# A change to a kernel

A Trainium2 kernel in raw Bass. Each change is traced through the code before it is run; then its result is given, and at the end why.

## The inputs

From the reference program:

~~~python
kernel_name = 'mk_conv_preact_d2_conv_nchw768_9aa759'
~~~

The reference program's inputs, by name, type and shape:

~~~text
x: float32 [2, 768, 64, 64]
L0_conv_in_proj_w: float32 [1536, 768]
L0_conv_conv_w: float32 [1536, 1, 3, 3]
L0_conv_conv_b: float32 [1536]
L0_conv_x_proj_w: float32 [56, 1536]
L0_conv_dt_w: float32 [1, 1536, 48]
L0_conv_dt_b: float32 [1, 1536]
L0_conv_A_log: float32 [1, 1536, 4]
L0_conv_D_param: float32 [1, 1536]
L0_conv_ln_g: float32 [1536]
L0_conv_ln_b: float32 [1536]
L0_conv_out_proj_w: float32 [768, 1536]
L1_conv_w1: float32 [2, 32, 24, 96]
L1_conv_b1: float32 [2, 32, 96]
L1_conv_w2: float32 [2, 32, 96, 24]
L1_conv_b2: float32 [2, 32, 24]
~~~

## The kernel

This version passes the check below. Parts that the changes do not touch are left out, as marked.

~~~python
from contextlib import ExitStack
import numpy as np
import concourse.bass as bass
from concourse import mybir
F32 = mybir.dt.float32
ALU = mybir.AluOpType
ACT = mybir.ActivationFunctionType
AX = mybir.AxisListType
P = 128
NB, C, H, W = 2, 768, 64, 64
L = H * W
DI = 2 * C
NS = 4
RANK = C // 16
KT = C // P
# ... lines 16 to 18 left out
T = ROWS * W
NCH = H // ROWS
TT = T // P
XR = RANK + 2 * NS
ONE = 64
NG = 32
GC = C // NG
BP = NG // 2
PC = 2 * GC
HID = 4 * GC
HM = 4 * HID // P
KW = 8
# ... lines 31 to 39 left out
CH2 = C // 2
class Bufs:
    pass
def setup_stage(nc, d, k):
    with ExitStack() as ctx:
        def sb(name, shape):
            return ctx.enter_context(nc.sbuf_tensor(name, shape, F32))
        def sem(name):
            return ctx.enter_context(nc.semaphore(name))
        NX = 4
        xbuf = sb("setup_x", [P, NX, L])
        group = sb("setup_group", [P, KT, C])
        stats = sb("setup_stats", [P, L // 512, 6])
        agg = sb("setup_agg", [P, KT, NB, 2])
        moments = sb("setup_moments", [P, KT, NB, 2])
# ... lines 55 to 59 left out
        gsum = sb("setup_gsum", [P, C])
        gmean = sb("setup_gmean", [P, KT * NB])
        gvar = sb("setup_gvar", [P, KT * NB])
        gsq = sb("setup_gsq", [P, KT * NB])
# ... lines 64 to 67 left out
        w_in = sem("setup_w_in")
# ... lines 69 to 71 left out
        chain = sem("setup_chain")
# ... lines 73 to 80 left out
        tiles = [(b, t) for b in range(NB) for t in range(KT)]
        @block.sync
        def _(sp):
            for n, (b, t) in enumerate(tiles):
# ... lines 85 to 87 left out
            sp.wait_ge(w_in, 16 * 10)
        @block.scalar
        def _(act):
# ... lines 91 to 100 left out
            act.dma_start(k.w_out[:, :, 0:CH2], wo[:, :, 0:CH2]).then_inc(wo_in, 16)
            act.dma_start(k.w_out[:, :, CH2 + 1:C + 1], wo[:, :, CH2:C]).then_inc(wo_in, 16)
            act.wait_ge(x_used, len(tiles) - NX)
            act.dma_start(group[:, :, :], d.group).then_inc(group_in, 16)
            act.dma_start(k.w_in[:, :, :], d.w_in.rearrange("(t p) m -> p t m", p=P)).then_inc(w_in, 16)
            act.dma_start(k.w_x[:, :, :], d.w_x.rearrange("(t p) m -> p t m", p=P)).then_inc(w_in, 16)
            act.dma_start(k.w_dt[0:RANK, :], d.w_dt).then_inc(w_in, 16)
            act.dma_start(k.w_dt[ONE:ONE + 1, :], d.dt_b).then_inc(w_in, 16)
            act.dma_start(k.w_dt[RANK:ONE, :], d.zeros).then_inc(w_in, 16)
            act.dma_start(k.conv_b[:, :], d.conv_b).then_inc(w_in, 16)
            act.dma_start(k.d_par[:, :], d.d_par).then_inc(w_in, 16)
            act.dma_start(k.f_w[:, :], d.f_w).then_inc(w_in, 16)
            act.dma_start(k.mask[:, :], d.mask).then_inc(w_in, 16)
            act.dma_start(k.xd[RANK:ONE, :], d.zeros[:, 0:T]).then_inc(w_in, 16)
# ... lines 115 to 119 left out
        def _(dve):
            steps = [0]
            def link(ins):
                steps[0] += 1
                ins.then_inc(chain, 1)
                dve.wait_ge(chain, steps[0])
            def moments_of(some):
                for n in some:
# ... lines 128 to 136 left out
            def halves(t):
                return [k.w_out[:, t, j * (CH2 + 1):j * (CH2 + 1) + CH2] for j in range(2)]
            dve.memset(k.xd[ONE:ONE + 1, :], 1.0)
            dve.memset(k.one[:, :], 1.0)
            dve.memset(k.w_out[:, :, CH2:CH2 + 1], 1.0)
# ... lines 142 to 145 left out
            for t in range(DT):
                dve.tensor_scalar(spread[:, 0, t, :], spread[:, 0, t, :], lnb[:, t:t + 1], None, ALU.mult)
                last = dve.tensor_scalar(spread[:, 1, t, :], spread[:, 1, t, :], lng[:, t:t + 1], 1.0 / DI, ALU.mult, ALU.mult)
            last.then_inc(spread_ok, 1)
            moments_of(range(3, 6))
            for n, (p, j, (dy, dx)) in enumerate(DIAGS):
                dve.tensor_scalar(k.conv_diag[:, n, :], ident[:, :],
                                  k.conv_w[:, 2 * p + j, 3 * dy + dx:3 * dy + dx + 1], None, ALU.mult)
# ... lines 154 to 156 left out
            link(dve.tensor_tensor(moments[:, :, :, 1], mean, mean, ALU.mult))
# ... lines 158 to 160 left out
            dve.tensor_copy(k.bv[:, :].rearrange("p (j c) -> p j c", j=2), ps_bv[:, :, 0:CH2])
            link(dve.tensor_copy(gsum[:, :].rearrange("p (j c) -> p j c", j=2), ps_g[:, :, 0:CH2]))
            for t in range(DT):
                for j, half in enumerate(halves(t)):
                    last = dve.scalar_tensor_tensor(half, half, lng[:, t:t + 1], gsum[:, j * CH2:(j + 1) * CH2],
                                                    ALU.mult, ALU.subtract)
            link(last)
            dve.wait_ge(grouped, 1)
            both = ps_group[:, 0:KT * NB * 2].rearrange("p (t b m) -> p (t b) m", b=NB, m=2)
            link(dve.tensor_copy(gmean[:, :], both[:, :, 0]))
            link(dve.tensor_tensor(gsq[:, :], gmean[:, :], gmean[:, :], ALU.mult))
# ... lines 172 to 174 left out
            dve.tensor_scalar(k.a_neg[:, :], k.a_neg[:, :], -1.0, None, ALU.mult)
# ... lines 176 to 178 left out
            dve.scalar_tensor_tensor(nb, gmean[:, :], -1.0, rs, ALU.mult, ALU.mult)
        @block.tensor
        def _(pe):
            pe.wait_ge(spread_ok, 2)
            pe.wait_ge(wo_in, 16 * 2)
            for m, ps in enumerate((ps_bv, ps_g)):
                for t in range(DT):
                    for j in range(2):
                        last = pe.matmul(ps[:, j, 0:CH2], spread[:, m, t, :], k.w_out[:, t, j * (CH2 + 1):j * (CH2 + 1) + CH2],
# ... lines 188 to 191 left out
            n = NB * 2
# ... lines 193 to 198 left out
class Chunk:
    def __init__(self, c, b=None, i=None, odd=None):
# ... lines 201 to 204 left out
        fixed = isinstance(c, int)
        self.fixed = fixed
        self.there = not fixed or 1 <= c <= NB * NCH
        self.first = fixed and self.there and self.i == 0
        self.last = fixed and self.there and self.i == NCH - 1
        self.rows = ROWS - 1 if self.last else ROWS
    def __add__(self, n):
        if self.fixed:
            return Chunk(self.c + n)
        return Chunk(self.c + n, self.b, self.i + n, (self.odd + n) % 2)
def chunk_loop(engine, body):
    for b in range(NB):
# ... lines 217 to 224 left out
def scan_stage(nc, d, k):
    with ExitStack() as ctx:
# ... lines 227 to 230 left out
        def sem(name):
            return ctx.enter_context(nc.semaphore(name))
# ... lines 233 to 238 left out
        xn = sb("xn", [P, KT, T])
# ... lines 240 to 251 left out
        xt = sb("xt", [P, TT, C])
        side = sb("side", [P, TT, C])
        row0 = sb("row0", [P, DT, W])
        ln = sb("ln", [P, 4, TT])
        ps_o = pb("ps_o", [P, TT, 2, 512])
        ps_i = pb("ps_i", [P, 512])
        ps_d = pb("ps_d", [P, 512])
        ps_x = pb("ps_x", [P, 512])
# ... lines 260 to 266 left out
        xp_done, xd_ready, bc_out, bc_in = sem("xp_done"), sem("xd_ready"), sem("bc_out"), [sem("b_in"), sem("c_in")]
# ... lines 268 to 273 left out
        xb_ready, z_ready, zsq_ready, zst_done, zst_kept = sem("xb_ready"), sem("z_ready"), sem("zsq_ready"), sem("zst_done"), sem("zst_kept")
        f1_done, f1_ready = sem("f1_done"), sem("f1_ready")
        z1_out = sem("z1_out")
        turn = sem("turn")
        per_chunk = [
            (in_done, NP), (xs_ready, NP), (xs_moved, NP), (centre_done, PE_PAIR), (u_ready, NP), (dt_done, NP),
            (abs_done, NP), (exp_done, NP), (q_ready, NP), (delta_ready, NP), (du_ready, NP), (da_ready, NP),
            (dbu_ready, NP), (scan_done, NP), (carry_kept, NP), (yc_done, NP), (half_done, NP), (sum_done, NP),
            (y_ready, NP), (y_used, NP), (ysq_ready, NP), (tap_done, TAPPED), (conv_done, 2), (skip_ready, NP), (conv_taken, 1), (bc_out, 16), (bc_in[0], 16), (bc_in[1], 16),
            (z_ready, TT), (zsq_ready, TT), (zst_done, TT), (f1_done, TT), (f1_ready, TT),
            (ln_step, 3), (var_ready, 1), (log_ready, 1), (rstd_ready, 1), (zst_kept, 1),
            (x_normed, 1), (xp_done, 1), (xd_ready, 1), (xb_ready, 1),
            (x_in, 16), (xt_in, 16), (z1_out, 32),
        ]
        block = ctx.enter_context(nc.Block())
        x_chunks = d.x[:, :, W:W + L].rearrange("b (t p) (i n) -> b i p t n", p=P, n=T)
# ... lines 290 to 295 stand in the diff
                if ch.c > 1 if ch.fixed else True:
                    sp.wait_ge(in_done, NP * ch.c)
                    sp.sem_inc(turn, 1)
                sp.dma_start(xn[:, :, :], x_chunks[ch.b, ch.i]).then_inc(x_in, 16)
            def load_x0(b):
                sp.dma_start(x0[:, :, :], d.x[b, :, 0:W].rearrange("(t p) w -> p t w", p=P)).then_inc(x0_in, 16)
            def spread_bc(ch):
                sp.wait_ge(xd_ready, ch.c + 1)
                sp.sem_inc(turn, 1)
                for part in bc_in:
                    sp.wait_ge(part, 16 * ch.c)
                    sp.sem_inc(turn, 1)
                sp.dma_start(d.bc.rearrange("o (n t) -> (o n) t", t=T), k.xd[RANK:XR, :]).then_inc(bc_out, 16)
                sp.wait_ge(bc_out, 16 * (ch.c + 1))
                sp.sem_inc(turn, 1)
                for m, used in enumerate((dbu_ready, yc_done)):
                    sp.wait_ge(used, NP * ch.c)
                    sp.sem_inc(turn, 1)
                    sp.dma_start(bc[:, m, :, :].rearrange("p n t -> p (n t)"),
                                 d.bc[:, m * NS * T:(m + 1) * NS * T].to_broadcast([P, NS * T])).then_inc(bc_in[m], 16)
            def store(ch):
                sp.wait_ge(f1_ready, TT * ch.c + TT)
                sp.sem_inc(turn, 1)
                for h in range(2):
                    sp.dma_start(z1_chunks[ch.b, ch.i, h], side[h * W:(h + 1) * W, :, :]).then_inc(z1_out, 16)
            def body(ch):
# ... lines 322 to 326 left out
                sp.wait_ge(zsq_ready, TT * ch.c)
                sp.sem_inc(turn, 1)
                sp.wait_ge(f1_done, TT * ch.c)
                sp.sem_inc(turn, 1)
                sp.dma_start(xt[:, :, :], xt_chunks[ch.c - 1]).then_inc(xt_in, 16)
# ... lines 332 to 341 left out
            store(END)
            sp.wait_ge(z1_out, 32 * (END.c + 1))
        @block.tensor
        def _(pe):
            def in_proj(ch, p):
# ... lines 347 to 350 left out
                for j in range(2):
                    m = (2 * p + j) * P
                    for t in range(KT):
                        last = pe.matmul(ps_i[:, j * T:j * T + n], k.w_in[:, t, m:m + P], xn[:, t, 0:n],
                                         start=(t == 0), stop=(t == KT - 1))
                last.then_inc(in_done, 1)
            def first_row(b, part):
                n = ROW_PARTS.index((b, part))
                pe.wait_ge(x0_normed, b + 1)
                if part.start:
                    pe.wait_ge(row0_ready, n)
                for j, m in enumerate(part):
                    for t in range(KT):
                        last = pe.matmul(ps_x[:, j * W:(j + 1) * W], k.w_in[:, t, m * P:(m + 1) * P], x0[:, t, :],
                                         start=(t == 0), stop=(t == KT - 1))
                last.then_inc(in0_done, 1)
            def convolve(ch, p):
                if p == SHARED:
                    pe.wait_ge(xd_ready, ch.c)
                    if not ch.fixed or ch.c > 2:
                        pe.wait_ge(zst_kept, ch.c - 2)
                    if ch.fixed and ch.c == 1:
# ... lines 373 to 380 left out
                for j in range(2):
                    out = ps_x[:, j * T:(j + 1) * T].rearrange("p (r w) -> p r w", w=W)
# ... lines 383 to 388 left out
            def x_proj(ch, p):
# ... lines 390 to 394 left out
                for j in range(2):
                    t = 2 * p + j
                    last = pe.matmul(ps_x[0:XR, 0:T], k.w_x[:, t, :], u[:, ch.odd, t, :], start=(t == 0), stop=(t == DT - 1))
# ... lines 398 to 408 left out
            def out_proj(ch, p, beside=None):
                pe.wait_ge(y_ready, NP * ch.c + p + 1)
                if p == 0:
                    pe.wait_ge(f1_ready, TT * ch.c)
                    pe.wait_ge(var_ready, ch.c)
                pe.wait_ge(ysq_ready, NP * ch.c + p + 1)
                for j in range(2):
                    t = 2 * p + j
                    for tt in range(TT):
                        cut = slice(tt * P, (tt + 1) * P)
                        lhs = y[:, p % RING, j, cut]
                        pe.matmul(ps_o[:, tt, 0, 0:CH2 + 1], lhs, k.w_out[:, t, 0:CH2 + 1],
                                  start=(t == 0), stop=(t == DT - 1))
                        if beside is not None:
                            result_sums(beside, 2 * j + tt)
                        pe.matmul(ps_o[:, tt, 1, 0:CH2], lhs, k.w_out[:, t, CH2 + 1:C + 1],
                                  start=(t == 0), stop=(t == DT - 1))
                        last = pe.matmul(ps_y[:, tt:tt + 1], ysq[:, p % 2, j, cut], k.one[:, :],
                                         start=(t == 0 and tt == 0), stop=(t == DT - 1), skip_group_check=True)
                last.then_inc(y_used, 1)
            def transform(ch, tt):
                pe.wait_ge(z_ready, TT * ch.c + tt + 1)
                for j in range(2):
                    last = pe.matmul(ps_o[:, tt, j, 0:CH2], k.f_w[:, :], xt[:, tt, j * CH2:(j + 1) * CH2],
                                     start=True, stop=True)
                last.then_inc(f1_done, 1)
            def result_sums(ch, part):
                if part == 0:
                    pe.wait_ge(xd_ready, (ch + 2).c + 1 if (ch + 2).there else END.c + 1)
                tt, half = part // 2, part % 2
# ... lines 439 to 445 stand in the diff
            def body(ch):
                prev, nxt, far = ch + -1, ch + 1, ch + 2
                def project(p):
                    if far.there:
                        in_proj(far, p)
                if prev.there:
                    out_proj(prev, NP - 1)
                step(ch, 2)
                project(0)
                if nxt.there:
                    convolve(nxt, SHARED)
                project(1)
# ... lines 458 to 460 left out
                if prev.there:
                    for tt in range(TT):
                        transform(prev, tt)
# ... lines 464 to 469 left out
                if (ch + 3).first:
                    pe.wait_ge(conv_taken, nxt.c + 1)
                    for b, part in ROW_PARTS[NP:]:
                        first_row(b, part)
# ... lines 474 to 485 left out
            one, two = Chunk(1), Chunk(2)
            for p in range(NP):
                first_row(*ROW_PARTS[p])
                in_proj(one, p)
            for p in (SHARED, PE_PAIR):
                convolve(one, p)
            for p in range(3):
                in_proj(two, p)
            for p in range(NP):
                x_proj(one, p)
            step(one, 0)
            for p in range(3, NP):
                in_proj(two, p)
            step(one, 1)
            chunk_loop(pe, body)
            out_proj(END, NP - 1)
            for tt in range(TT):
                transform(END, tt)
            pe.wait_ge(zst_kept, END.c)
            for part in range(4):
                result_sums(END, part)
        @block.scalar
        def _(act):
            def norm(ch):
                act.wait_ge(x_in, 16 * (ch.c + 1))
                for t in range(KT):
                    last = act.activation(xn[:, t, :], xn[:, t, :], ACT.Identity,
# ... lines 513 to 520 left out
            def take_row(b, part):
                act.wait_ge(in0_done, ROW_PARTS.index((b, part)) + 1)
                act.activation(row0[:, part.start:part.stop, :], ps_x[:, 0:len(part) * W].rearrange("p (m w) -> p m w", w=W),
# ... lines 524 to 540 left out
            def centre(ch, p):
                if not ch.fixed or ch.c > 1:
# ... lines 543 to 547 left out
                for j in range(2):
                    t = 2 * p + j
                    if p in PE_TAPS:
                        last = act.activation(u[:, ch.odd, t, :], ps_x[:, j * T:(j + 1) * T], ACT.Identity, bias=k.conv_b[:, t:t + 1])
# ... lines 552 to 564 left out
            def take_xd(ch):
# ... lines 566 to 568 left out
                act.activation(k.xd[0:XR, :], ps_x[0:XR, 0:T], ACT.Copy).then_inc(xd_ready, 1)
# ... lines 570 to 588 left out
                act.wait_ge(du_ready, NP * ch.c + p + 1)
                for j in range(2):
                    t = 2 * p + j
                    last = act.activation(u[:, ch.odd, t, :], u[:, ch.odd, t, :], ACT.Copy, scale=k.d_par[:, t:t + 1])
                last.then_inc(skip_ready, 1)
            def square(ch, p):
                act.wait_ge(y_ready, NP * ch.c + p + 1)
                act.wait_ge(y_used, NP * ch.c + p - 1)
                act.activation(ysq[:, p % 2, :, :], y[:, p % RING, :, :], ACT.Square).then_inc(ysq_ready, 1)
            def inverse_deviation(ch):
                act.wait_ge(var_ready, ch.c + 1)
                act.activation(ln[:, 3, :], ln[:, 2, :], ACT.Ln).then_inc(log_ready, 1)
                act.wait_ge(log_ready, ch.c + 1)
# ... lines 602 to 609 stand in the diff
                act.activation(side[:, tt, :].rearrange("p (j c) -> p j c", j=2), ps_o[:, tt, :, 0:CH2],
                               ACT.Copy).then_inc(f1_ready, 1)
            def body(ch):
                prev, nxt, far = ch + -1, ch + 1, ch + 2
                if nxt.there:
                    take_xs(nxt, 5)
                if prev.there:
                    square(prev, 5)
                times_d(ch, 0)
                if far.there:
                    norm(far)
                act.preload_act_table_set("natural_log_exp_and_others")
                decay(ch, 1)
                log_part(ch, 2)
                for p in range(1, 4):
# ... lines 625 to 632 left out
                    if p == 2:
                        if nxt.there:
                            centre(nxt, PE_PAIR)
                        if prev.there:
                            for tt in range(TT):
                                take_transform(prev, tt)
# ... lines 639 to 641 left out
                    if p == 3 and prev.there:
                        for tt in range(TT):
                            square_result(prev, tt)
# ... lines 645 to 647 left out
                    if (ch + 3).first and p == 3:
                        for b, part in ROW_PARTS[NP:]:
                            take_row(b, part)
# ... lines 651 to 669 left out
            one, two = Chunk(1), Chunk(2)
            norm_row(0)
            norm(one)
            for p in range(NP):
                take_row(*ROW_PARTS[p])
                take_xs(one, p)
                if p < SHARED:
                    centre(one, p)
            norm(two)
            for p in (SHARED, PE_PAIR):
                centre(one, p)
            for p in range(2):
                take_xs(two, p)
                centre(two, p)
            silu(one)
            take_xd(one)
            log_part(one, 0)
            act.wait_ge(carry_zero, 1)
            decay(one, 0)
            for p in range(2, NP - 1):
                take_xs(two, p)
                if p < SHARED:
                    centre(two, p)
            log_part(one, 1)
            chunk_loop(act, body)
# ... lines 695 to 703 stand in the diff
                dve.wait_ge(centre_done, PE_PAIR * ch.c + p + 1)
                if ch.first:
                    dve.wait_ge(xs_zero, 2 * NP * ch.b + p + 1)
                if ch.last:
                    dve.wait_ge(xs_zero, 2 * NP * ch.b + NP + p + 1)
                base = TAPPED * ch.c + TAP_END[p] - 2 * len(DVE_TAPS[p])
                for n, (dy, dx) in enumerate(DVE_TAPS[p]):
                    for j in range(2):
                        t = 2 * p + j
                        if n:
                            dve.wait_ge(tap_done, base + 2 * n - 1 + j)
                        a, e = max(0, 1 - dx), W - max(0, dx - 1)
                        out = u[:, ch.odd, t, :].rearrange("p (r w) -> p r w", w=W)[:, :, a:e]
                        dve.scalar_tensor_tensor(out, xs[:, t, dy:dy + ROWS, a + dx - 1:e + dx - 1],
                                                 k.conv_w[:, t, 3 * dy + dx:3 * dy + dx + 1], out,
                                                 ALU.mult, ALU.add).then_inc(tap_done, 1)
# ... lines 720 to 725 left out
            def times_u(ch, p):
# ... lines 727 to 729 left out
                dve.tensor_tensor(du[:, :, :], delta[:, :, :], u[:, ch.odd, 2 * p:2 * p + 2, :], ALU.mult).then_inc(du_ready, 1)
            def first_state(ch, p):
                dve.tensor_copy(st[:, :, :, 0], carry[:, 2 * p:2 * p + 2, :])
            def inflow(ch, p):
# ... lines 734 to 737 left out
                dve.tensor_tensor(st[:, :, :, 1:T + 1], du[:, :, None, :].to_broadcast([P, 2, NS, T]),
                                  bc[:, 0:1, :, :].to_broadcast([P, 2, NS, T]), ALU.mult).then_inc(dbu_ready, 1)
            def scan(ch, p):
# ... lines 741 to 744 left out
                dve.tensor_tensor_scan(states, da[:, :, :, :].rearrange("p j n t -> p (j n t)"), states, 0.0,
                                       ALU.mult, ALU.add).then_inc(scan_done, 1)
# ... lines 747 to 750 left out
            def times_c(ch, p):
# ... lines 752 to 755 left out
                dve.tensor_tensor(v, v, bc[:, 1:2, :, :].to_broadcast([P, 2, NS, T]), ALU.mult).then_inc(yc_done, 1)
# ... lines 757 to 770 left out
            def layer_norm(ch):
# ... lines 772 to 775 left out
                dve.tensor_scalar(mean, ps_o[:, :, 0, CH2], 1.0 / DI, None, ALU.mult).then_inc(ln_step, 1)
                dve.wait_ge(ln_step, n + 1)
                dve.tensor_tensor(sq, mean, mean, ALU.mult).then_inc(ln_step, 1)
                dve.wait_ge(ln_step, n + 2)
                dve.scalar_tensor_tensor(var, ps_y[:, 0:TT], 1.0 / DI, sq, ALU.mult, ALU.subtract).then_inc(ln_step, 1)
                dve.wait_ge(ln_step, n + 3)
                dve.tensor_scalar(var, var, 0.0, LN_EPS, ALU.max, ALU.add).then_inc(var_ready, 1)
            def result(ch):
                dve.wait_ge(rstd_ready, ch.c + 1)
                dve.wait_ge(xb_ready, ch.c + 1)
                for tt in range(TT):
                    tile = xt[:, tt, :].rearrange("p (j c) -> p j c", j=2)
                    dve.scalar_tensor_tensor(tile, ps_o[:, tt, :, 0:CH2], ln[:, 3, tt:tt + 1], tile,
                                             ALU.mult, ALU.add).then_inc(z_ready, 1)
            def keep_sums(ch):
                dve.wait_ge(zst_done, TT * ch.c + TT)
                dve.wait_ge(zst_kept, ch.c)
                dve.tensor_tensor(k.sums[:, ch.b, :], k.sums[:, ch.b, :], ps_x[:, 0:KT], ALU.add).then_inc(zst_kept, 1)
# ... lines 794 to 824 left out
            one, two = Chunk(1), Chunk(2)
# ... lines 826 to 829 left out
            for p in range(PE_PAIR):
                convolve(one, p)
            for p in range(2):
                convolve(two, p)
            softplus(one, 0)
            times_u(one, 0)
            first_state(one, 0)
            inflow(one, 0)
            chunk_loop(dve, body)
            layer_norm(END)
            result(END)
            keep_sums(END)
        @block.gpsimd
        def _(pool):
            for s, n in per_chunk:
                pool.sem_inc(s, n)
# ... lines 846 to 856 left out
            def body(ch):
# ... lines 858 to 860 left out
                for tt in range(TT):
                    last = pool.tensor_tensor(xt[:, tt, :], xt[:, tt, :], k.bv[:, :], ALU.add)
# ... lines 863 to 865 left out
def mlp_stage(nc, d, k):
    with ExitStack() as ctx:
# ... lines 868 to 871 left out
        def sem(name):
            return ctx.enter_context(nc.semaphore(name))
        PAD = 16
        NPOS = KW * H
        QC = C // 4
        UNITS = 16
        zt = sb("zt", [P, 2, KW, C + PAD])
        zt0 = sb("zt0", [P, C + PAD])
        w1 = sb("mlp_w1", [P, BP, HM * P])
        w2 = sb("mlp_w2", [P, BP, HM, 2 * PC])
        b1 = sb("mlp_b1", [P, BP, HM])
        b2 = sb("mlp_b2", [P, BP, 2 * PC])
        f_h = sb("f_h", [P, 3, 2, H])
        i_h = sb("i_h", [P, P])
        spec = sb("spec", [P, 2, NPOS])
        hid = sb("hid", [P, 2, HM, NPOS])
        val = sb("val", [P, 2, KW // 2, 2 * PC])
        clip = sb("clip", [P, 2, KW // 2, 2 * PC])
        shr = sb("shr", [P, KW // 2, 2, C])
        inv = sb("inv", [P, KW, C])
        cols = sb("cols", [P, KW, C])
        member = sb("member", [P, KT, NG])
        ones = sb("mlp_ones", [H, P])
        gm = sb("gm", [P, NB, NG])
        gv = sb("gv", [P, NB, NG])
        gt = sb("gt", [P, NB, NG])
        pick = sb("pick", [P, NB, BP])
        scale = sb("scale", [P, NB, BP])
        shift = sb("shift", [P, NB, BP])
        now = sb("now", [P, 2, BP])
        ps_f = pb("ps_f", [P, 2, 512])
# ... lines 903 to 911 stand in the diff
        v_done, val_ready, clip_ready, shr_ready = sem("v_done"), sem("val_ready"), sem("clip_ready"), sem("shr_ready")
        inv_in = [sem(f"inv_in{quarter}") for quarter in range(4)]
        c_done, cols_ready = sem("c_done"), sem("cols_ready")
        z2_out = [sem(f"z2_out{quarter}") for quarter in range(4)]
        res_in = [sem(f"res_in{quarter}") for quarter in range(4)]
        now_ok = sem("now_ok")
        turn = sem("m_turn")
        per_step = [(f_done, BP), (spec_ready, BP), (h_done, HM * BP), (hid_act, 2 * BP), (hid_dve, BP), (v_done, BP),
                    (val_ready, BP), (clip_ready, BP), (shr_ready, BP), (c_done, UNITS),
                    (cols_ready, UNITS)] + [(s, 64) for s in inv_in] + [(s, 32) for s in z2_out] + [(s, 16) for s in res_in]
        block = ctx.enter_context(nc.Block())
        z1_tiles = d.z1.rearrange("b (t r) h c -> b t (r h) c", r=2)
        z2_cols = d.z2.rearrange("b h (t r) c -> b r h t c", r=2)
        PER = NST + 1
        def images(engine, step, end=None):
            with engine.Fori(0, NB) as b:
# ... lines 928 to 937 left out
        def _(sp):
            def hold(sem_, value):
                sp.wait_ge(sem_, value)
                sp.sem_inc(turn, 1)
            for b in range(NB):
                sp.dma_start(inv[0:H, b, :], d.z1[b, 0]).then_inc(zero_in, 16)
            sp.dma_start(member[:, :, :], d.member).then_inc(table_in, 16)
            sp.dma_start(f_h[:, :, :, :], d.f_h).then_inc(table_in, 16)
            sp.dma_start(i_h[:, :], d.i_h).then_inc(table_in, 16)
            def load(b, t):
                sp.dma_start(zt[:, t % 2, :, 0:C], z1_tiles[b, t * KW:(t + 1) * KW].rearrange("t p c -> p t c")
                             ).then_inc(z_in[t % 2], 16)
            def store(b, n, t, quarter):
                part = slice(quarter * QC, (quarter + 1) * QC)
                hold(cols_ready, UNITS * (n + 2) + UNITS // 4 * (quarter + 1))
                if t < NST:
                    for r in range(2):
                        sp.dma_start(z2_cols[b, r, :, t * KW:(t + 1) * KW, part],
                                     cols[r * H:(r + 1) * H, :, part]).then_inc(z2_out[quarter], 16)
                else:
                    hold(z2_out[quarter], 32 * (n + 2))
                    sp.dma_start(d.z2[b, :, 0:2, part], cols[0:H, 0:2, part]).then_inc(z2_out[quarter], 32)
            def residual(b, n, t, quarter):
                part = slice(quarter * QC, (quarter + 1) * QC)
                hold(z2_out[quarter], 32 * (n + 2))
                if t < NST:
                    sp.dma_start(cols[:, :, part], z1_tiles[b, t * KW:(t + 1) * KW, :, part].rearrange("t p c -> p t c")
                                 ).then_inc(res_in[quarter], 16)
                else:
                    sp.dma_start(cols[0:H, 0:2, part], d.z1[b, 0:2, :, part].rearrange("q h c -> h q c")
                                 ).then_inc(res_in[quarter], 16)
            def step(b, n, t):
                m = width_of(t)
# ... lines 971 to 978 stand in the diff
                    if t:
                        store(b, n - 1, t - 1, quarter)
                    hold(c_done, UNITS * (n + 1) + UNITS // 4 * (quarter + 1))
                    hold(shr_ready, BP * (n + 2) + 4 * quarter + 4)
                    part = slice(quarter * QC, (quarter + 1) * QC)
                    for f in range(2):
                        for r in range(2):
                            sp.dma_start(inv[r * H:(r + 1) * H, f:m:2, part],
                                         shr[f * H:(f + 1) * H, 0:m // 2, r, part]).then_inc(inv_in[quarter], 16)
                residual(b, n, t, 3)
                if t + 2 < NST:
                    hold(f_done, BP * (n + 3))
                    load(b, t + 2)
            def end(b, n):
                for quarter in range(4):
                    store(b, n, NST, quarter)
            images(sp, step, end)
            for quarter in range(4):
                sp.wait_ge(z2_out[quarter], 32 * (NB * PER + 2))
        @block.gpsimd
        def _(pool):
            for s, n in per_step:
# ... lines 1001 to 1006 stand in the diff
            for b in range(NB):
                for t in range(KT):
                    pe.matmul(ps_c[:, b * NG:(b + 1) * NG], k.sums[:, b, t:t + 1].to_broadcast([P, P]),
                              member[:, t, :], start=(t == 0), stop=(t == KT - 1))
            pe.wait_ge(ones_ok, 1)
# ... lines 1012 to 1021 stand in the diff
                for j in range(width):
                    cut = slice(a * PC, a * PC + PC + PAD)
                    lhs, f = (zt0[:, cut], 1 + j) if buf is None else (zt[:, buf, j, cut], 0)
                    for r in range(2):
                        last = pe.matmul(ps_f[r * H:(r + 1) * H, a % 2, j * H:(j + 1) * H], lhs, f_h[:, f, r, :],
                                         start=True, stop=True)
                last.then_inc(f_done, 1)
            def hidden(b, n, a, buf, width):
                pe.wait_ge(spec_ready, BP * (n + 2) + a + 1)
                if buf is None:
                    pe.wait_ge(dc_done, BP * b + (a + 1))
                pe.wait_ge(hid_act, 2 * (BP * (n + 2) + a))
                pe.wait_ge(hid_dve, BP * (n + 2) + a)
                for t in range(HM):
                    pe.matmul(ps_h[:, t, 0:width * H], w1[:, a, t * P:(t + 1) * P], spec[:, a % 2, 0:width * H],
                              start=True, stop=True).then_inc(h_done, 1)
            def second(n, a, width):
# ... lines 1039 to 1041 left out
                for f in range(width // 2):
                    for t in (1, 0, 2):
                        out, w = ps_v[:, a % 2, f * 2 * PC:(f + 1) * 2 * PC], w2[:, a, t, :]
# ... lines 1045 to 1049 left out
            def inverse(n, unit, t):
                quarter, f, share = place(unit, t)
                pe.wait_ge(inv_in[quarter], 64 * (n + 3))
                pe.wait_ge(cols_ready, UNITS * (n + 2) + share * unit)
                pe.matmul(ps_c[:, 0:2 * QC], i_h[:, :], inv[:, 2 * f:2 * f + 2, quarter * QC:(quarter + 1) * QC],
                          start=True, stop=True).then_inc(c_done, share)
            def step(b, n, t):
                width = width_of(t)
                buf = t % 2 if t < NST else None
                if buf is None:
                    pe.wait_ge(z0_in, 16 * (b + 1))
                else:
                    pe.wait_ge(z_in[buf], 16 * (NST // 2 * b + (t // 2 + 1)))
                transform(n, 0, buf, width)
# ... lines 1064 to 1069 stand in the diff
                    if t:
                        inverse(n - 1, a, t - 1)
                second(n, BP - 1, width)
            def end(b, n):
                for unit in range(4):
                    inverse(n, unit, NST)
            images(pe, step, end)
        @block.scalar
        def _(act):
            def relu(n, a, width):
                act.wait_ge(v_done, BP * (n + 2) + max(a - 1, 0))
                for t in range(2):
                    act.wait_ge(h_done, HM * (BP * (n + 2) + a) + t + 1)
                    act.activation(hid[:, a % 2, t, 0:width * H], ps_h[:, t, 0:width * H], ACT.Relu,
                                   bias=b1[:, a, t:t + 1]).then_inc(hid_act, 1)
# ... lines 1085 to 1100 stand in the diff
            links = [0]
            def link(ins):
                links[0] += 1
                ins.then_inc(chain, 1)
                dve.wait_ge(chain, links[0])
            dve.memset(ones[:, :], 1.0).then_inc(ones_ok, 1)
            dve.wait_ge(stats_ok, 1)
# ... lines 1108 to 1114 stand in the diff
            link(dve.tensor_tensor(gt[:, :, :], gm[:, :, :], gm[:, :, :], ALU.mult))
            for b in range(NB):
                last = dve.scalar_tensor_tensor(gv[:, b, :], squares[:, b, :], 1.0 / (GC * L), gt[:, b, :],
                                                ALU.mult, ALU.subtract)
            link(last)
            dve.tensor_scalar(gt[:, :, :], gv[:, :, :], 0.0, GN_EPS, ALU.max, ALU.add).then_inc(var_ok, 1)
            dve.wait_ge(root_ok, 1)
            for b in range(NB):
                last = dve.scalar_tensor_tensor(gm[:, b, :], gm[:, b, :], -float(H), gv[:, b, :], ALU.mult, ALU.mult)
            link(last)
            for table, out in ((gv, scale), (gm, shift)):
                pairs = table[:, :, :].rearrange("p b (a e) -> p b a e", e=2)
                link(dve.tensor_scalar(pick[:, :, :], pairs[:, :, :, 0], k.mask[:, 0:1], None, ALU.mult))
                for b in range(NB):
# ... lines 1129 to 1140 stand in the diff
                dve.tensor_scalar(spec[:, a % 2, 0:width * H], ps_f[:, a % 2, 0:width * H], now[:, 0, a:a + 1], None,
                                  ALU.mult).then_inc(spec_ready, 1)
                if buf is None:
                    dve.wait_ge(spec_ready, BP * (n + 2) + a + 1)
                    dve.tensor_scalar(spec[0:H, a % 2, 0:1], spec[0:H, a % 2, 0:1], now[0:H, 1, a:a + 1], None,
                                      ALU.add).then_inc(dc_done, 1)
            def relu(n, a, width):
                t = HM - 1
                dve.wait_ge(v_done, BP * (n + 2) + max(a - 1, 0))
                dve.wait_ge(h_done, HM * (BP * (n + 2) + a + 1))
                dve.tensor_scalar(hid[:, a % 2, t, 0:width * H], ps_h[:, t, 0:width * H], b1[:, a, t:t + 1], 0.0,
                                  ALU.add, ALU.max).then_inc(hid_dve, 1)
            def shrink(n, a, width):
# ... lines 1154 to 1157 left out
                dve.tensor_tensor(v, ps_v[:, a % 2, 0:m * 2 * PC].rearrange("p (f c) -> p f c", f=m),
                                  b2[:, a:a + 1, :].to_broadcast([P, m, 2 * PC]), ALU.add).then_inc(val_ready, 1)
# ... lines 1160 to 1164 left out
                dve.tensor_tensor(shr[:, 0:m, :, a * PC:(a + 1) * PC], v.rearrange("p f (r c) -> p f r c", r=2),
                                  cl.rearrange("p f (r c) -> p f r c", r=2), ALU.subtract).then_inc(shr_ready, 1)
            def add_cols(n, unit, t):
                quarter, f, share = place(unit, t)
                rows = P if t < NST else H
                if unit % (UNITS // share // 4) == 0:
                    dve.wait_ge(res_in[quarter], 16 * (n + 3))
                dve.wait_ge(c_done, UNITS * (n + 2) + share * (unit + 1))
                v = cols[0:rows, 2 * f:2 * f + 2, quarter * QC:(quarter + 1) * QC]
# ... lines 1174 to 1196 left out
def last_stage(nc, d, k):
    with ExitStack() as ctx:
        def sb(name, shape):
            return ctx.enter_context(nc.sbuf_tensor(name, shape, F32))
        def sem(name):
            return ctx.enter_context(nc.semaphore(name))
        U = 2
        E = 4
        N = NB * L // (U * P)
        z = sb("last_z", [P, E, U, C])
        o = sb("last_o", [P, E, U, C])
# ... lines 1208 to 1218 left out
        def _(pool):
            pool.sem_inc(back, U * E)
            for s in taken:
                pool.sem_inc(s, E)
            for s in o_out:
                pool.sem_inc(s, 16)
        @block.sync
        def _(sp):
            sp.dma_start(i_w[:, :], d.i_w).then_inc(m_in, 16)
            with sp.Fori(0, N // E) as i:
                for e in range(E):
                    m = E * i + e
                    sp.wait_ge(back, U * (m + 1))
                    sp.sem_inc(turn, 1)
                    sp.dma_start(z[:, e, :, :], zs[m]).then_inc(z_in[e], 16)
        @block.tensor
        def _(pe):
            pe.wait_ge(m_in, 16)
            with pe.Fori(0, N // E) as i:
                for e in range(E):
                    m = E * i + e
                    pe.wait_ge(z_in[e], 16 * (i + 1))
                    for t in range(U):
                        pe.wait_ge(taken[t], m + E - 1)
                        for j in range(2):
                            last = pe.matmul(ps[:, e % 2, t, j, 0:CH2], i_w[:, :], z[:, e, t, j * CH2:(j + 1) * CH2],
# ... lines 1245 to 1247 left out
        def _(dve):
            with dve.Fori(0, N // E) as i:
                for e in range(E):
# ... lines 1251 to 1253 left out
                    dve.tensor_copy(o[:, e, 0, :].rearrange("p (j c) -> p j c", j=2), ps[:, e % 2, 0, :, 0:CH2]).then_inc(taken[0], 1)
        @block.scalar
        def _(act):
            with act.Fori(0, N // E) as i:
                for e in range(E):
# ... lines 1259 to 1261 left out
                    act.activation(o[:, e, 1, :].rearrange("p (j c) -> p j c", j=2), ps[:, e % 2, 1, :, 0:CH2],
# ... lines 1263 to 1268 left out
def build(nc, d):
    with ExitStack() as kept:
# ... lines 1271 to 1273 left out
        k.sums = keep(kept, "sums", [P, NB, KT])
        k.mask = keep(kept, "mask", [P, 2])
        with ExitStack() as first:
            k.w_in = keep(first, "w_in", [P, KT, DI])
            k.w_out = keep(first, "w_out", [P, DT, C + 1])
            k.one = keep(first, "one", [P, 1])
# ... lines 1280 to 1286 left out
            k.gn_scale = keep(first, "gn_scale", [P, KT, NB])
            k.gn_shift = keep(first, "gn_shift", [P, KT, NB])
            k.bv = keep(first, "bv", [P, C])
# ... lines 1290 to 1295 left out
def constants():
    n = np.arange(H)
    angle = 2 * np.pi * np.outer(n, n) / H
    cos, sin = np.cos(angle), np.sin(angle)
    norm = 1 / np.sqrt(H)
# ... lines 1301 to 1305 left out
    two = np.eye(2)
    zero = np.zeros((H, H))
# ... lines 1308 to 1313 left out
    group = np.zeros((C, C))
    for g in range(NG):
        group[g * GC:(g + 1) * GC, g * GC:(g + 1) * GC] = 1 / GC
    member = np.repeat(np.eye(NG), GC, axis=0)
    first = (np.arange(P) % H < GC).astype(np.float64)
    tables = dict(
        f_w=np.kron(two, f) * norm, i_w=np.kron(two, i) * norm, f_h=f_h * norm, i_h=i_h * norm,
        group=group.reshape(KT, P, C).transpose(1, 0, 2), member=member.reshape(KT, P, NG).transpose(1, 0, 2),
# ... lines 1322 to 1325 left out
def layouts(x, L0_conv_in_proj_w, L0_conv_conv_w, L0_conv_conv_b, L0_conv_x_proj_w, L0_conv_dt_w, L0_conv_dt_b,
# ... lines 1327 to 1330 left out
    padded = np.zeros((NB, C, L + W), f32)
    padded[:, :, 0:L] = x.reshape(NB, C, L)
# ... lines 1333 to 1335 left out
    w1, b1 = np.asarray(L1_conv_w1), np.asarray(L1_conv_b1)
    w2, b2 = np.asarray(L1_conv_w2), np.asarray(L1_conv_b2)
    m1 = np.zeros((BP, P, 2, 2, HID), f32)
    m2 = np.zeros((BP, 2, 2, HID, 2, 2, GC), f32)
    v1 = np.zeros((BP, 2, 2, HID), f32)
    v2 = np.zeros((BP, 2, 2, GC), f32)
    for a in range(BP):
        for e in range(2):
            g = 2 * a + e
            for r in range(2):
                m1[a, e * GC:(e + 1) * GC, e, r] = w1[0, g]
                m1[a, H + e * GC:H + (e + 1) * GC, e, r] = w1[1, g]
                m2[a, e, 0, :, r, e] = w2[0, g]
                m2[a, e, 1, :, r, e] = w2[1, g]
                v1[a, e, r] = b1[r, g]
                v2[a, r, e] = b2[r, g]
    return dict(
        x=padded, x_tok=x.transpose(0, 2, 3, 1).reshape(NB * L, C),
        w_in=np.asarray(L0_conv_in_proj_w).T, w_out=np.asarray(L0_conv_out_proj_w).T,
# ... lines 1355 to 1358 left out
        mlp_w1=m1.reshape(BP, P, HM * P).transpose(1, 0, 2),
        mlp_w2=m2.reshape(BP, HM, P, 2 * PC).transpose(2, 0, 1, 3),
        mlp_b1=v1.reshape(BP, HM, P).transpose(2, 0, 1), mlp_b2=v2.reshape(1, BP * 2 * PC),
    )
def kernel(**inputs):
# ... lines 1364 to 1373 left out
    d.z1 = nc.dram_tensor("z1", (NB, W, H, C), F32, kind="Internal").ap()
    d.z2 = nc.dram_tensor("z2", (NB, H, W, C), F32, kind="Internal").ap()
    d.out = nc.dram_tensor("out_tok", (NB * L, C), F32, kind="ExternalOutput").ap()
    build(nc, d)
    r = run_bass_kernel_spmd(nc, [arrays], core_ids=[0])
    return r.results[0]["out_tok"].reshape(NB, H, W, C).transpose(0, 3, 1, 2)
~~~

## The check

Each version is built for the chip and then run in the instruction-level simulator with its race detector on. The run must end, and the outputs must be finite and agree with the reference within bounds. A version can fail by a data race, a semaphore race, a deadlock, NaN or inf, wrong values, a read of memory that it has not written, or a refusal by the build. The simulator fills memory that was never written with NaN and refuses most reads of bytes that still belong to an earlier tile.

## Change 1, to the kernel above

~~~diff
--- before.py
+++ after.py
@@ -290,6 +290,10 @@
         xt_chunks = d.x_tok.rearrange("(g t p) c -> g p t c", t=TT, p=P)
         z1_chunks = d.z1.rearrange("b q (i t h) c -> b i h q t c", t=TT, h=2)
         END = Chunk(NB * NCH)
+        def squares(ch):
+            if ch.fixed and ch.c == END.c:
+                return xn[:, :, :].rearrange("p t n -> p (t n)").rearrange("p (t c) -> p t c", c=C)
+            return side
         @block.sync
         def _(sp):
             def load_x(ch):
@@ -439,7 +443,7 @@
                 if half == 0:
                     pe.wait_ge(zsq_ready, TT * ch.c + tt + 1)
                 for t in range(half * KT // 2, (half + 1) * KT // 2):
-                    last = pe.matmul(ps_x[:, t:t + 1], side[:, tt, t * P:(t + 1) * P], k.one[:, :],
+                    last = pe.matmul(ps_x[:, t:t + 1], squares(ch)[:, tt, t * P:(t + 1) * P], k.one[:, :],
                                      start=(part == 0 and t == 0), stop=(tt == TT - 1), skip_group_check=True)
                 if half:
                     last.then_inc(zst_done, 1)
@@ -602,8 +606,9 @@
                 act.activation(ln[:, 3, :], ln[:, 3, :], ACT.Exp, scale=-0.5).then_inc(rstd_ready, 1)
             def square_result(ch, tt):
                 act.wait_ge(z_ready, TT * ch.c + tt + 1)
-                act.wait_ge(z1_out, 32 * (ch.c + 1))
-                act.activation(side[:, tt, :], xt[:, tt, :], ACT.Square).then_inc(zsq_ready, 1)
+                if not (ch.fixed and ch.c == END.c):
+                    act.wait_ge(z1_out, 32 * (ch.c + 1))
+                act.activation(squares(ch)[:, tt, :], xt[:, tt, :], ACT.Square).then_inc(zsq_ready, 1)
             def take_transform(ch, tt):
                 act.wait_ge(f1_done, TT * ch.c + tt + 1)
                 act.wait_ge(zst_done, TT * ch.c)
@@ -695,9 +700,9 @@
             square(END, 5)
             inverse_deviation(END)
             for tt in range(TT):
+                square_result(END, tt)
+            for tt in range(TT):
                 take_transform(END, tt)
-            for tt in range(TT):
-                square_result(END, tt)
         @block.vector
         def _(dve):
             def convolve(ch, p):
@@ -903,9 +908,10 @@
         ps_h = pb("ps_h", [P, HM, 512])
         ps_v = pb("ps_v", [P, 2, 512])
         ps_c = pb("ps_c", [P, 512])
-        w_in, table_in, z0_in = sem("mlp_w_in"), sem("table_in"), sem("z0_in")
+        w_in = [sem(f"mlp_w_in{quarter}") for quarter in range(4)]
+        b_in, table_in, z0_in = sem("mlp_b_in"), sem("table_in"), sem("z0_in")
         z_in = [sem(f"z_in{n}") for n in range(2)]
-        chain, ones_ok, zero_in, stats_ok, sign_ok, pad_ok = sem("m_chain"), sem("ones_ok"), sem("zero_in"), sem("stats_ok"), sem("sign_ok"), sem("pad_ok")
+        chain, ones_ok, zero_in, stats_ok, sign_ok, pad_ok, flipped = sem("m_chain"), sem("ones_ok"), sem("zero_in"), sem("stats_ok"), sem("sign_ok"), sem("pad_ok"), sem("flipped")
         var_ok, log_ok, root_ok = sem("m_var_ok"), sem("m_log_ok"), sem("m_root_ok")
         f_done, spec_ready, dc_done = sem("f_done"), sem("spec_ready"), sem("dc_done")
         h_done, hid_act, hid_dve = sem("h_done"), sem("hid_act"), sem("hid_dve")
@@ -971,8 +977,10 @@
                 if t == 0:
                     hold(f_done, BP * (n + 2))
                     load(b, 0)
+                    sp.dma_start(zt0[:, 0:C], z1_tiles[b, 0]).then_inc(z0_in, 16)
+                    for some in w_in:
+                        sp.wait_ge(some, 32)
                     load(b, 1)
-                    sp.dma_start(zt0[:, 0:C], z1_tiles[b, 0]).then_inc(z0_in, 16)
                 for quarter in range(4):
                     if quarter:
                         residual(b, n, t, quarter - 1)
@@ -1001,6 +1009,16 @@
                 pool.sem_inc(s, 2 * n)
             pool.memset(zt[:, :, :, C:C + PAD], 0.0)
             pool.memset(zt0[:, C:C + PAD], 0.0).then_inc(pad_ok, 1)
+            pool.wait_ge(pad_ok, 1)
+            for quarter in range(4):
+                some = slice(4 * quarter, 4 * quarter + 4)
+                pool.wait_ge(w_in[quarter], 32)
+                im_re = w1[H:P, some, :].rearrange("p a (e r m) -> p (a e) r m", e=2, r=2)[:, :, 0, :]
+                parts = [im_re] + [w2[p0:p1, some, t, 0:PC] for p0, p1, t in ((96, 128, 0), (0, 64, 1), (32, 64, 2), (64, 128, 2))]
+                for n, part in enumerate(parts):
+                    pool.tensor_scalar(part, part, -1.0, None, ALU.mult).then_inc(flipped, 1)
+                    pool.wait_ge(flipped, len(parts) * quarter + n + 1)
+                pool.sem_inc(sign_ok, 1)
         @block.tensor
         def _(pe):
             pe.wait_ge(table_in, 16 * 3)
@@ -1012,10 +1030,9 @@
             pe.wait_ge(zero_in, 16 * NB)
             for b in range(NB):
                 for j in range(2):
-                    last = pe.matmul(ps_h[:, 2 * b + j, 0:CH2] if b * 2 + j < HM else ps_v[:, 0, 0:CH2], ones[:, :],
-                                     inv[0:H, b, j * CH2:(j + 1) * CH2], start=True, stop=True)
+                    last = pe.matmul((ps_h, ps_v)[b][:, j, 0:CH2], ones[:, :], inv[0:H, b, j * CH2:(j + 1) * CH2],
+                                     start=True, stop=True)
             last.then_inc(stats_ok, 1)
-            pe.wait_ge(sign_ok, 1)
             pe.wait_ge(pad_ok, 1)
             def transform(n, a, buf, width):
                 pe.wait_ge(spec_ready, BP * (n + 2) + max(a - 1, 0))
@@ -1064,6 +1081,8 @@
                 for a in range(BP):
                     if a + 1 < BP:
                         transform(n, a + 1, buf, width)
+                    if t == 0 and a % 4 == 0:
+                        pe.wait_ge(sign_ok, a // 4 + 1)
                     hidden(b, n, a, buf, width)
                     if a:
                         second(n, a - 1, width)
@@ -1085,16 +1104,19 @@
             def step(b, n, t):
                 for a in range(BP):
                     relu(n, a, width_of(t))
-            act.dma_start(w1[:, :, :], d.mlp_w1).then_inc(w_in, 16)
-            act.dma_start(b1[:, :, :], d.mlp_b1).then_inc(w_in, 16)
-            act.dma_start(w2[:, :, :, :], d.mlp_w2).then_inc(w_in, 16)
-            act.dma_start(b2[:, :, :].rearrange("p a c -> p (a c)"), d.mlp_b2.to_broadcast([P, BP * 2 * PC])).then_inc(w_in, 16)
+            act.wait_ge(zero_in, 16 * NB)
+            act.dma_start(b1[:, :, :], d.mlp_b1).then_inc(b_in, 16)
+            act.dma_start(b2[:, :, :].rearrange("p a c -> p (a c)"), d.mlp_b2.to_broadcast([P, BP * 2 * PC])).then_inc(b_in, 16)
+            for quarter in range(4):
+                some = slice(4 * quarter, 4 * quarter + 4)
+                act.dma_start(w1[:, some, :], d.mlp_w1[:, some, :]).then_inc(w_in[quarter], 16)
+                act.dma_start(w2[:, some, :, :], d.mlp_w2[:, some, :, :]).then_inc(w_in[quarter], 16)
             act.wait_ge(var_ok, 1)
             act.preload_act_table_set("natural_log_exp_and_others")
             act.activation(gt[:, :, :], gt[:, :, :], ACT.Ln).then_inc(log_ok, 1)
             act.wait_ge(log_ok, 1)
             act.activation(gv[:, :, :], gt[:, :, :], ACT.Exp, scale=-0.5).then_inc(root_ok, 1)
-            act.wait_ge(w_in, 16 * 4)
+            act.wait_ge(b_in, 16 * 2)
             images(act, step)
         @block.vector
         def _(dve):
@@ -1108,7 +1130,7 @@
             squares = ps_c[:, 0:NB * NG].rearrange("p (b g) -> p b g", b=NB)
             for b in range(NB):
                 for j in range(2):
-                    per_channel = (ps_h[:, 2 * b + j, 0:CH2] if b * 2 + j < HM else ps_v[:, 0, 0:CH2]).rearrange("p (g c) -> p g c", c=GC)
+                    per_channel = (ps_h, ps_v)[b][:, j, 0:CH2].rearrange("p (g c) -> p g c", c=GC)
                     last = dve.tensor_reduce(gm[:, b, j * BP:(j + 1) * BP], per_channel, AX.X, ALU.add)
             link(last)
             link(dve.tensor_scalar(gm[:, :, :], gm[:, :, :], float(np.sqrt(W)) / (GC * L), None, ALU.mult))
@@ -1129,12 +1151,7 @@
                     last = dve.scalar_tensor_tensor(out[:, b, :], pairs[:, b, :, 1], k.mask[:, 1:2], pick[:, b, :],
                                                     ALU.mult, ALU.add)
                 link(last)
-            dve.wait_ge(w_in, 16 * 4)
-            im_re = w1[H:P, :, :].rearrange("p a (e r m) -> p (a e) r m", e=2, r=2)[:, :, 0, :]
-            dve.tensor_scalar(im_re, im_re, -1.0, None, ALU.mult)
-            for p0, p1, t in ((96, 128, 0), (0, 64, 1), (32, 64, 2), (64, 128, 2)):
-                last = dve.tensor_scalar(w2[p0:p1, :, t, 0:PC], w2[p0:p1, :, t, 0:PC], -1.0, None, ALU.mult)
-            last.then_inc(sign_ok, 1)
+            dve.wait_ge(b_in, 16 * 2)
             def take_spec(n, a, buf, width):
                 dve.wait_ge(f_done, BP * (n + 2) + a + 1)
                 dve.wait_ge(h_done, HM * (BP * (n + 2) + max(a - 1, 0)))
~~~

### Trace

1. Hunks in order.
 - `squares(ch)`: for the fixed END chunk a view of `xn`, otherwise `side`.
 - `result_sums`: the PE stationary operand comes from `squares(ch)`.
 - `square_result`: writes `squares(ch)`; the `z1_out` wait is dropped for END.
 - Act tail: END's squares now precede END's `take_transform`.
 - mlp semaphores: `w_in` becomes four, plus `b_in` and `flipped`.
 - sp step: `zt0` load moved up, four `w_in` waits before `load(b, 1)`.
 - Pool: the sign flips, in quarters, with `flipped` and `sign_ok`.
 - PE: statistics go to `(ps_h, ps_v)[b]`; the early `sign_ok` wait is removed.
 - PE step: `sign_ok` wait at t == 0, a % 4 == 0.
 - Act: loads after `zero_in`, split in quarters; waits on `b_in`.
 - DVE: reads the new banks; flips removed; waits on `b_in`.

2. Shape of the `xn` view. `xn` is [128, KT, T] with KT = 6. ROWS is not printed, but `ps_o` of [P, TT, 2, 512] must fit in PSUM beside `ps_i`, `ps_d`, `ps_x` and `ps_y`, and `result_sums(END)` runs parts 0..3 with `tt = part // 2`, so TT = 2 and T = 256. Then KT·T = 1536 = 2·768, so the view is [128, 2, 768], the shape of `side`. The slices `t * P:(t + 1) * P` for t = 0..5 reach 768 and stay inside.

3. Can a square land in `xn` while something still uses it? The last reader is `in_proj(32)`, issued through `far` in body(30), or earlier than the tail in any case. Act takes chunk 32's projections in `take_xs`, and END's square waits `z_ready >= TT*32 + tt + 1`. That increment comes from DVE `result(END)`, which waits `rstd_ready`, downstream of END's whole chain, which itself consumed those projections. The last `x_in` DMA precedes `norm(32)`; `(ch + 3).there` stops any load for chunk 33. The bytes are free.

4. Do writer and reader agree on the buffer? `square_result(END, tt)` is called with `END`, which is fixed, as is the tail's `result_sums(END, part)`. Loop chunks with `fixed` False short-circuit to `side`, and peeled earlier chunks have c != 32. PE waits `zsq_ready >= TT*32 + tt + 1` at half 0, so each half of the view is written before it is read. Both sides choose `xn`.

5. Is the dropped `z1_out` wait needed? It kept squares from overwriting `side` while it was being stored. END's squares no longer touch `side`. What about `take_transform(END)` overwriting chunk 31's contents? It waits `zst_done >= TT*32`; with the preset of TT this means chunk 31's sums are complete. Chunk 31's squares in turn waited `z1_out >= 32*32`, the finished store of chunk 31. `store(END)` waits `f1_ready`, and sp ends on `z1_out >= 32*33`. All the orderings of `side` survive.

6. Does the swapped Act order deadlock? Squares wait only `z_ready`, given by DVE without either Act step. PE's tail runs `out_proj(END, NP-1)`, then `transform(END)` on `z_ready`, then `result_sums`. Act `take_transform` then waits `f1_done`, which PE has raised. Square and transform both merely read `xt`. No cycle.

7. mlp loads. `act.wait_ge(zero_in, 32)` depends on the two `inv` loads, sp's first instructions. Then come b1, b2 (`b_in` to 32) and per quarter w1[:, 4q:4q+4] and w2[:, 4q:4q+4] (`w_in[q]` to 32). Two DMAs share each semaphore; the Trainium skill's DMA page warns that a partial count can be met by a mixture of in-flight DMAs. Here every wait is for the full total of 32, so none passes early.

8. sp step at t = 0: `hold(f_done, BP*(n+2))`, where the preset 2·16 = 32 passes for n = 0. Then load 0, `zt0`, the four waits, load 1. The `w_in` DMAs need nothing from sp after `zero_in`. For b = 1 the waits are already met. `zt0` reuse: every transform of the previous image is counted by that same `hold`, so moving its load earlier crosses no reader. These waits lack a `turn` increment; they guard no byte of `zt`, so no order depends on them, and constant waits already stand directly before DMAs in the setup stage.

9. Pool flips. HID = 96, HM = 3, so a w1 row is 384 = 2·2·96; `im_re` is [64, 8, 96] with step 192. Merging (a e) holds since 2·192 = 384. The w2 parts are [rows, 4, 48], starting at partitions 96, 0, 32 and 64. All are SBUF, which GpSimd may use (PSUM it may not). Are two parts overlapping? Rows 32–64 occur in t = 1 and t = 2, different bytes. The five parts are disjoint, and cover what the removed DVE code covered when the quarters join. Each part is flipped once, outside the image loop.

10. Counts of `flipped`: quarter 0 waits 1..5, quarter 3 waits 16..20; each equals the total after that instruction. The Trainium skill's GPSIMD page says consecutive Pool instructions are no barrier between cores, so completion must be waited on. `pool.wait_ge(flipped, ...)` after each does so before `pool.sem_inc(sign_ok, 1)`. `pad_ok` is raised to 1 by the second memset and is waited by Pool and PE alike.

11. PE use of the weights. At t = 0: a = 0 waits `sign_ok` 1, a = 4 waits 2, a = 12 waits 4. `hidden(a)` reads w1[:, a] after the wait; `second(n, a - 1)` reads w2[:, a - 1], whose quarter was already awaited, e.g. at a = 4 it reads index 3 of quarter 0. `second(n, 15)` follows the wait for 4. Pool's flips follow `w_in`, so the DMAs are ordered too. Later t and b = 1 follow in PE order. Pool waits on nothing from PE, hence no cycle.

12. What did the removed early `sign_ok` wait on PE also order? It put PE's first transforms after DVE's statistics. Now transforms 0 and 1 may write `ps_f[0]` and `ps_f[1]` early; DVE then reads `ps_h`, `ps_v`, `ps_c`, whose banks are separate (2+3+2+1 = 8). `hidden` writes `ps_h` only after `spec_ready >= 32 + a + 1`, an increment DVE gives in `take_spec`, after all its statistics. `second` and `inverse` come later on PE. So the PSUM reads are protected by `spec_ready`.

13. Statistics targets: b = 0 uses `ps_h` banks 0 and 1, b = 1 uses `ps_v` banks 0 and 1; each holds 384 of 512 columns. DVE's `(ps_h, ps_v)[b][:, j, 0:CH2]` is the same expression after `stats_ok`, which the last matmul raises.

14. Biases: Act's `relu` reads `b1` and DVE reads `b1`, `b2`; both wait `b_in >= 32`. The old name `w_in` as a single semaphore is gone from all printed mlp lines. Act's Ln/Exp chain still depends on `var_ok`, raised by DVE before its `b_in` wait. Nothing stalls.

15. Weighing. No fault is found. The riskiest new accesses are PE's weight reads behind Pool's quartered flips, closed by `pe.wait_ge(sign_ok, a // 4 + 1)`, and the reuse of `xn`, closed by END's `z_ready` wait. The remaining doubt lies in left-out lines. The forecast is that the version passes.

Verdict before the run: it passes the check (chance of passing: 88 in 100).

### Result

The version passed the check.

## Why change 1 passed

A near version failed with a data race:

~~~text
RaceCondition: Serialization hazard (Pool instruction with Q7 core 4 writing SBUF partitions 64-79 then Pool instruction with Q7 core 0 writing SBUF partitions 64-79): the earlier instruction is Pool instruction #95 and engine Pool is only synchronized with Pool instructions through #93 when the current instruction issues; two Q7 cores both reading, or both writing, the same 16 SBUF partitions at the same time can corrupt data and hang the Pool engine (seen on trn2 hardware). Make the Pool engine wait for the earlier instruction's completion before it issues the current one.
Earlier instruction:
[cut]
~~~

From that version to this one:

~~~diff
--- before.py
+++ after.py
@@ -912,5 +912,5 @@
         b_in, table_in, z0_in = sem("mlp_b_in"), sem("table_in"), sem("z0_in")
         z_in = [sem(f"z_in{n}") for n in range(2)]
-        chain, ones_ok, zero_in, stats_ok, sign_ok, pad_ok = sem("m_chain"), sem("ones_ok"), sem("zero_in"), sem("stats_ok"), sem("sign_ok"), sem("pad_ok")
+        chain, ones_ok, zero_in, stats_ok, sign_ok, pad_ok, flipped = sem("m_chain"), sem("ones_ok"), sem("zero_in"), sem("stats_ok"), sem("sign_ok"), sem("pad_ok"), sem("flipped")
         var_ok, log_ok, root_ok = sem("m_var_ok"), sem("m_log_ok"), sem("m_root_ok")
         f_done, spec_ready, dc_done = sem("f_done"), sem("spec_ready"), sem("dc_done")
@@ -1010,12 +1010,14 @@
             pool.memset(zt[:, :, :, C:C + PAD], 0.0)
             pool.memset(zt0[:, C:C + PAD], 0.0).then_inc(pad_ok, 1)
+            pool.wait_ge(pad_ok, 1)
             for quarter in range(4):
                 some = slice(4 * quarter, 4 * quarter + 4)
                 pool.wait_ge(w_in[quarter], 32)
                 im_re = w1[H:P, some, :].rearrange("p a (e r m) -> p (a e) r m", e=2, r=2)[:, :, 0, :]
-                pool.tensor_scalar(im_re, im_re, -1.0, None, ALU.mult)
-                for p0, p1, t in ((96, 128, 0), (0, 64, 1), (32, 64, 2), (64, 128, 2)):
-                    last = pool.tensor_scalar(w2[p0:p1, some, t, 0:PC], w2[p0:p1, some, t, 0:PC], -1.0, None, ALU.mult)
-                last.then_inc(sign_ok, 1)
+                parts = [im_re] + [w2[p0:p1, some, t, 0:PC] for p0, p1, t in ((96, 128, 0), (0, 64, 1), (32, 64, 2), (64, 128, 2))]
+                for n, part in enumerate(parts):
+                    pool.tensor_scalar(part, part, -1.0, None, ALU.mult).then_inc(flipped, 1)
+                    pool.wait_ge(flipped, len(parts) * quarter + n + 1)
+                pool.sem_inc(sign_ok, 1)
         @block.tensor
         def _(pe):
~~~

The place most likely to break was the sign flips moved to Pool. The parts do not all start at one partition: `im_re` starts at H = 64, then the `w2` parts at 96, 0, 32 and 64. Q7 cores are counted from the operand's start partition, so some pairs of these instructions put different cores on the same 16 partitions, for example `im_re` and the part at 96.

The near version issued the five `tensor_scalar` instructions of a quarter with nothing between them, and the first of them with no completion wait after the memsets. Its message names Q7 core 4 and then core 0, both writing partitions 64-79. Core 4 reaches 64-79 in an instruction that starts at partition 0, and core 0 in one that starts at 64. Pool was synchronized only through #93 when the hazard with #95 arose. No flip covers more than 64 partitions, so no flip uses core 4: among the printed Pool instructions of this stage the earlier one can only be a memset of all 128 partitions. The later one is a flip from partition 64, and the first of those is `im_re`; the lines of the message that name the two instructions are cut off.

The passing version adds `pool.wait_ge(pad_ok, 1)` after the memsets, and after every flip `.then_inc(flipped, 1)` with `pool.wait_ge(flipped, len(parts) * quarter + n + 1)`. Each flip therefore completes before the next is issued. The deciding rule, two cores on the same 16 partitions, comes from the message; the GPSIMD page supplies that consecutive Pool instructions are no barrier between cores. That the wait also protects a chip run: not run.

The trace in hindsight. The forecast was right. Step 10 decided it: it recounted the waits as 1..5 and 16..20, which fits 5 parts times 4 quarters = 20, and named the missing barrier between Q7 cores. It did not say that differing start partitions put different cores on one group of partitions, and step 9 asked only whether bytes overlap, which they do not. It mentions the `pad_ok` wait by count alone, without the memset-to-flip hazard it closes. Step 2 derived TT and T because `ROWS` is left out; steps 3 and 11 lean on left-out lines of the loops. The pass settles, in the simulator, the `xn` reuse and the removed early `sign_ok` wait.

To carry over. When work moves to Pool as consecutive instructions whose operands start at different partitions, check that a completion wait stands between each pair, the preceding memset included, even if the bytes are disjoint.
